# A change to a kernel

A Trainium2 kernel in Tile for eight cores. Each change is traced through the code before it is run; then its result is given, and at the end why.

## The inputs

From the reference program:

~~~python
kernel_name = 'mk_macaron_d1_jaxref_r8_f5131b'
~~~

The reference program's inputs, by name, type and shape, before any split over the cores:

~~~text
L0_attn_hidden_states: bfloat16 [4, 512, 256]
L0_attn_w_qkv: bfloat16 [768, 256]
L0_attn_w_o: bfloat16 [256, 256]
L0_ffn_Wg: bfloat16 [256, 8]
L0_ffn_w1: bfloat16 [8, 256, 1024]
L0_ffn_w2: bfloat16 [8, 1024, 256]
~~~

## The kernel

This version passes the check below.

~~~python
import ml_dtypes
import numpy as np
import concourse.bass as bass
import concourse.tile as tile
from concourse import mybir
from concourse.libnrt import (
    CoreAddress,
    get_dma_mask_from_physical,
    logical_to_physical_core_id,
)
F32 = mybir.dt.float32
BF = mybir.dt.bfloat16
ALU = mybir.AluOpType
AF = mybir.ActivationFunctionType
AX = mybir.AxisListType
E = 8
NS = 88
TS = 7 * NS
PIECES = [(q, min(128, TS - q)) for q in range(0, TS, 128)] + [(TS, NS)]
CAP = 640.0
NEG = -30000.0
def input_shard_spec():
    return {"L0_attn_hidden_states": (("core_a", "core_b"), None, None)}
def _tables():
    p = np.arange(128)
    us = (p[:, None] < p[None, :]).astype(np.float32)
    tri = np.where(p[None, :] <= p[:, None], 0.0, NEG)
    j = np.arange(NS)[None, :]
    bf = np.concatenate(
        [
            np.eye(128),
            1024.0 * np.eye(128) - us,
            tri,
            j - p[:, None],
            j - p[:, None] - 128,
            -np.ones((128, 128)),
            np.ones((128, 128)),
        ],
        axis=1,
    )
    core = np.zeros((8, 128, 44), np.float32)
    for c in range(8):
        b, h = c // 2, c % 2
        own = [4 * b + h, 4 * b + 3 - h]
        glob = [4 * (r // 2) + (r % 2 if t == 0 else 3 - r % 2) for r in range(8) for t in range(2)]
        for t in range(2):
            core[c, :, t * 16 : (t + 1) * 16] = [
                float(g < own[t] and not (t == 1 and g == own[0])) for g in glob
            ]
        core[c, :, 32] = h
        core[c, :, 33] = 1 - h
        core[c, :, 34] = 0.0 if h else NEG
        core[c, :, 35] = NEG if h else 0.0
        core[c, :, 36] = -((p % 32) == 16).astype(np.float32)
        core[c, :, 37] = p
        core[c, :, 38] = p + 128
        core[c, :, 39] = 1e-5
    return bf.astype(ml_dtypes.bfloat16), core
def _route(arm, rank):
    dst = logical_to_physical_core_id(arm.logical - arm.logical % 8 + rank, arm.node_id_4)
    a = CoreAddress.from_physical(dst)
    return dict(pid=a.pnc, routing_id=a.rid, dma_engine_mask=get_dma_mask_from_physical(arm.pa.phys, dst))
def kernel(tc: tile.TileContext, ins: dict, outs: list) -> None:
    nc = tc.nc
    x_d = ins["L0_attn_hidden_states"]
    wqkv_d = ins["L0_attn_w_qkv"]
    wo_d = ins["L0_attn_w_o"]
    wg_d = ins["L0_ffn_Wg"]
    w1_d = ins["L0_ffn_w1"]
    w2_d = ins["L0_ffn_w2"]
    out = outs[0]
    tb_np, core_np = _tables()
    tb_d = nc.inline_tensor(tb_np, name="tb")
    core_d = nc.inline_tensor(core_np, name="coretab")
    V, S, P, G = nc.vector, nc.scalar, nc.tensor, nc.gpsimd
    from contextlib import ExitStack
    with ExitStack() as st:
        const = st.enter_context(tc.sbuf_pool(name="const", bufs=1))
        wk = st.enter_context(tc.sbuf_pool(name="wk", bufs=2))
        ps = st.enter_context(tc.psum_pool(name="ps", bufs=1))
        def pA(shape, dt=F32):
            return ps.tile(shape, dt, tag="A", bufs=6, name="pA")
        def pC(shape, dt=F32):
            return ps.tile(shape, dt, tag="C", bufs=2, name="pC")
        fin = const.tile([128, 8, 2, 256], BF, name="fin")
        cntR = [const.tile([1, 8, 16], F32, name=f"cntR{i}") for i in range(2)]
        recvT = const.tile([128, 2, 256], BF, name="recvT")
        wB = [const.tile([128, 2048], BF, name=f"wB{e}") for e in range(E)]
        cc = st.enter_context(
            tc.collective(
                replica_groups=[list(range(8))],
                shared_outs=[fin[:], cntR[0][:], cntR[1][:], recvT[:]] + [w[:] for w in wB[2:]],
                sems=13,
            )
        )
        S.preload_act_table_set("natural_log_exp_and_others")
        pid = nc.sync.partition_id()
        h = pid % 2
        xt = const.tile([128, 2, 256], BF, name="xt")
        nc.sync.dma_start(xt[:, 0, :], x_d[0, bass.ds(h * 128, 128), :])
        nc.sync.dma_start(xt[:, 1, :], x_d[0, bass.ds(384 - h * 128, 128), :])
        tb = const.tile([128, tb_np.shape[1]], BF, name="tb")
        nc.scalar.dma_start(tb[:], tb_d[:, :])
        wg = const.tile([128, 2, E], BF, name="wg")
        nc.scalar.dma_start(wg[:], wg_d[:, :].rearrange("(c p) e -> p c e", p=128))
        ct = const.tile([128, 44], F32, name="ct")
        wA = [const.tile([128, 2048], BF, name=f"wA{e}") for e in range(E)]
        w1 = [[w[e][:, 0:1024].rearrange("p (c f) -> p c f", c=2) for w in (wA, wB)] for e in range(E)]
        w2 = [[w[e][:, 1024:2048].rearrange("p (k d) -> p k d", k=4) for w in (wA, wB)] for e in range(E)]
        wqkv = const.tile([128, 6, 256], BF, name="wqkv")
        wo = const.tile([128, 2, 256], BF, name="wo")
        loads = []
        def load(eng, e, own, hh):
            half = hh if own == 0 else 1 - hh
            loads.append(eng.dma_start(w1[e][own], w1_d[e, :, bass.ds(half * 512, 512)].rearrange("(c p) f -> p c f", p=128)))
            loads.append(eng.dma_start(w2[e][own], w2_d[e, bass.ds(half * 512, 512), :].rearrange("(k p) d -> p k d", p=128)))
        load(nc.sync, 0, 0, h)
        load(nc.sync, 0, 1, h)
        load(nc.sync, 1, 0, h)
        nc.sync.dma_start(ct[:], core_d[bass.ds(pid, 1), :, :].rearrange("o p f -> (o p) f"))
        load(nc.sync, 2, 0, h)
        load(nc.sync, 1, 1, h)
        for e in range(3, E):
            load(nc.sync, e, 0, h)
        for k in range(12, len(loads)):
            tc.add_manual_dep(
                loads[k].ins,
                loads[k - 3].ins.name,
                mybir.DependencyInfo(mybir.DependencyClass.Sync, mybir.DependencyReason.DATA),
                reason="leave the queues free for the sends",
            )
        def load_attention(after):
            for d in (
                nc.sync.dma_start(wqkv[:], wqkv_d[:, :].rearrange("(a p) f -> p a f", p=128)),
                nc.sync.dma_start(wo[:], wo_d[:, :].rearrange("(a p) f -> p a f", p=128)),
            ):
                tc.add_manual_dep(
                    d.ins,
                    after.ins.name,
                    mybir.DependencyInfo(mybir.DependencyClass.Sync, mybir.DependencyReason.DATA),
                    reason="behind the expert weights",
                )
        def send_weights(es):
            for arm in tc.SwitchCoreId([mybir.EngineType.Pool], n=128):
                rt = _route(arm, (arm.logical % 8) ^ 1)
                for e in es:
                    cc.remote_dma(wB[e][:], wA[e][:], remote_sem=cc.sems[5 + e], **rt)
                for e in es:
                    cc.wait_inc(cc.sems[5 + e], bin(rt["dma_engine_mask"]).count("1"), acquire=[wB[e][:]])
        ident = tb[:, 0:128]
        A0 = tb[:, 128:256]
        tri = tb[:, 256:384]
        iota = [tb[:, 384 + t * NS : 384 + (t + 1) * NS] for t in range(2)]
        o = 384 + 2 * NS
        nones = tb[:, o : o + 128]
        ones = tb[:, o + 128 : o + 256]
        eps = const.tile([128, 1], F32, name="eps")
        V.memset(eps[:], 1e-5)
        limit = const.tile([1, 1], F32, name="limit")
        V.memset(limit[:], 256.0 - NS)
        onesf = const.tile([1, 128], F32, name="onesf")
        V.memset(onesf[:], 1.0)
        ncs = const.tile([128, E], F32, name="ncs")
        pcs = pC([128, E])
        for c in range(2):
            P.matmul(pcs[:], lhsT=nones, rhs=wg[:, c, :], start=c == 0, stop=c == 1)
        V.tensor_copy(ncs[:], pcs[:])
        wqp = const.tile([128, 2, 4, 128], BF, name="wqp")
        wkp = const.tile([128, 2, 4, 128], BF, name="wkp")
        wvT = const.tile([128, 2, 256], BF, name="wvT")
        woT = const.tile([128, 2, 256], BF, name="woT")
        va = const.tile([128, 4, 16, 17], BF, name="va")
        Mp = const.tile([128, 4, 4, 4, 32], BF, name="Mp")
        rep = [const.tile([128, 2, 8], F32, name=f"rep{i}") for i in range(2)]
        V.memset(wqp[:], 0.0)
        for i in range(2):
            V.memset(rep[i][:], 3.0e38)
        V.memset(wkp[:], 0.0)
        V.memset(va[:, :, :, 16:17], 1.0)
        V.memset(Mp[:], 0.0)
        def order(first, then):
            tc.add_manual_dep(
                then.ins,
                first.ins.name,
                mybir.DependencyInfo(mybir.DependencyClass.NoSync, mybir.DependencyReason.DATA),
                reason="program order",
            )
        def warm(n, first=None):
            if n:
                pw = pA([128, 512])
                for _ in range(n):
                    m = P.matmul(pw[:], lhsT=wqp[:, 0, 0, :], rhs=wqp[:, 0, :, :], start=True, stop=True)
                    if first is not None:
                        order(first, m)
        def stats():
            mv = wk.tile([128, 2, 2], F32, name="mv")
            rs = wk.tile([128, 2], F32, name="rs")
            def one(t, src):
                stt = wk.tile([128, 6], F32, name="stt")
                V.bn_stats(stt[:], src)
                V.bn_aggr(mv[:, t, :], stt[:])
                S.activation(rs[:, t : t + 1], mv[:, t, 1:2], AF.Ln, bias=eps)
                S.activation(rs[:, t : t + 1], rs[:, t : t + 1], AF.Exp, scale=-0.5)
            return mv, rs, one
        def normalise(t, src, dst, mv, rs):
            return V.tensor_scalar(dst[:, t, :], src[:, t, :], mv[:, t, 0:1], rs[:, t : t + 1], ALU.subtract, ALU.mult)
        def transpose_tile(t, src, dst, copy):
            pt = pA([128, 2, 128], BF)
            for c in range(2):
                P.transpose(pt[:, c, :], src[:, t, c * 128 : (c + 1) * 128], ident)
            copy(dst[:, :, t * 128 : (t + 1) * 128], pt[:])
        def moe_start():
            xT = wk.tile([128, 2, 256], BF, name="xT")
            plg = pA([128, 2, E])
            lg = wk.tile([128, 2, E], F32, name="lg")
            mv, rs, one = stats()
            plast = [None]
            def tile_(t, xb, src):
                transpose_tile(t, xb, xT, S.copy)
                for c in range(2):
                    plast[0] = P.matmul(plg[:, t, :], lhsT=xT[:, c, t * 128 : (t + 1) * 128], rhs=wg[:, c, :], start=c == 0, stop=c == 1)
                one(t, src)
                V.scalar_tensor_tensor(lg[:, t, :], ncs[:], mv[:, t, 0:1], plg[:, t, :], ALU.mult, ALU.add)
            return lg, mv, rs, tile_, plast
        def moe(i, xb, x_res, finish, hooks, start):
            T = f"m{i}"
            lg, mv, rs, _, plast = start
            warm(3, plast[0])
            mx = wk.tile([128, 2, 8], F32, name="mx")
            lgr = wk.tile([128, 2, E], F32, name="lgr")
            un = wk.tile([128, 2, E], BF, name="un")
            xn = wk.tile([128, 2, 256], BF, name="xn")
            for t in range(2):
                V.max(mx[:, t, :], lg[:, t, :])
            V.tensor_copy(rep[i][:, :, 0:2], mx[:, :, 0:2])
            for t in range(2):
                V.match_replace(lgr[:, t, :], rep[i][:, t, :], lg[:, t, :], -3.0e38)
            sel = V.tensor_scalar(un[:], lgr[:], -2.9e38, None, ALU.is_gt)
            for t in range(2):
                order(sel, normalise(t, xb, xn, mv, rs))
            pcum = pA([128, 3, 2, E])
            P.matmul(pcum[:, 0, 0, :], lhsT=A0, rhs=un[:, 0, :], start=True, stop=True)
            P.matmul(pcum[:, 0, 1, :], lhsT=A0, rhs=un[:, 1, :], start=True, stop=False)
            P.matmul(pcum[:, 0, 1, :], lhsT=nones, rhs=un[:, 0, :], start=False, stop=True)
            P.matmul(pcum[0:1, 1, :, :], lhsT=nones[:, 0:1], rhs=un[:], start=True, stop=True)
            for t in range(2):
                P.matmul(pcum[0:1, 2, 0, :], lhsT=nones[:, 0:1], rhs=un[:, t, :], start=t == 0, stop=t == 1)
            rk = wk.tile([128, 2, E], BF, name="rk")
            V.tensor_copy(rk[:], pcum[:, 0, :, :])
            warm(2)
            cnt = const.tile([1, 16], F32, name="cnt" + T)
            S.activation(cnt[:], pcum[0:1, 1, :, :].rearrange("p t e -> p (t e)"), AF.Copy, bias=128.0)
            over = const.tile([1, E + 1], F32, name="over" + T)
            S.activation(over[:, 0:E], pcum[0:1, 2, 0, :], AF.Relu, bias=limit[:], accum_out=over[:, E : E + 1])
            flag = nc.values_load(over[:, E : E + 1].bitcast(mybir.dt.int32))
            inc = cc.remote_dma_broadcast_einops(cntR[i][:], cnt[:], remote_sem=cc.sems[i], repeat="R p f -> S p R f")
            cc.wait_inc(cc.sems[i], inc, acquire=[cntR[i][:]])
            Gh = wk.tile([128, 2, E, NS], BF, name="Gh", bufs=1)
            for q in range(2):
                for t in range(2):
                    onehot = V.tensor_tensor(
                        Gh[:, t, q * 4 : q * 4 + 4, :],
                        iota[t].unsqueeze(1).to_broadcast([128, 4, NS]),
                        rk[:, t, q * 4 : q * 4 + 4].unsqueeze(2).to_broadcast([128, 4, NS]),
                        ALU.is_equal,
                    )
            W = V if i == 0 else G
            if "sends" in hooks:
                hooks["sends"]()
            xg = wk.tile([128, 2, E, NS], BF, name="xg", bufs=1)
            for q in range(2):
                for c in range(2):
                    pg = pA([128, 4, NS])
                    for t in range(2):
                        P.matmul(pg[:], lhsT=xn[:, t, c * 128 : (c + 1) * 128], rhs=Gh[:, t, q * 4 : q * 4 + 4, :], start=t == 0, stop=t == 1)
                    if c == 0:
                        S.copy(xg[:, c, q * 4 : q * 4 + 4, :], pg[:])
                    else:
                        V.tensor_copy(xg[:, c, q * 4 : q * 4 + 4, :], pg[:])
            ex = wk.tile([128, 2, E], F32, name="ex")
            sm = wk.tile([128, 2], F32, name="sm")
            W.tensor_tensor(ex[:], lg[:], mx[:, :, 0:1].to_broadcast([128, 2, E]), ALU.subtract)
            for t in range(2):
                S.activation(ex[:, t, :], ex[:, t, :], AF.Exp, scale=rs[:, t : t + 1], accum_out=sm[:, t : t + 1])
            gate = wk.tile([128, 2, E], F32, name="gate")
            lpos = wk.tile([128, 2, E], F32, name="lpos")
            gpos = wk.tile([128, 2, E], F32, name="gpos")
            pr = wk.tile([1, 2, E, 16], F32, name="pr")
            def gates():
                order(onehot, V.reciprocal(sm[:], sm[:]))
                W.tensor_tensor(gate[:], ex[:], sm[:].unsqueeze(2).to_broadcast([128, 2, E]), ALU.mult)
                W.tensor_scalar(gate[:], gate[:], 0.5, None, ALU.mult)
                W.tensor_tensor(lpos[:], rk[:], ct[:, 37:39].unsqueeze(2).to_broadcast([128, 2, E]), ALU.add)
                for t in range(2):
                    W.tensor_tensor(
                        pr[:, t, :, :],
                        cntR[i][:].rearrange("o r (t e) -> o e (r t)", e=E),
                        ct[0:1, t * 16 : (t + 1) * 16].unsqueeze(1).to_broadcast([1, E, 16]),
                        ALU.mult,
                    )
            NP = len(PIECES)
            ysb = [wk.tile([128, 256], BF, name=f"ysb{p}", bufs=1) for p in range(NP)]
            GT = wk.tile([128, 2, NP, 128], BF, name="GT", bufs=1)
            yT = wk.tile([128, 2, TS], BF, name="yT", bufs=1)
            hTs = {}
            last = [None]
            def up(e, hf):
                if hf == 0:
                    hTs[e] = wk.tile([128, 8, NS], BF, name="hT", bufs=3)
                ph = pA([128, 4, NS])
                for f in range(4):
                    for c in range(2):
                        P.matmul(ph[:, f, :], lhsT=w1[e][hf][:, c, f * 128 : f * 128 + 128], rhs=xg[:, c, e, :], start=c == 0, stop=c == 1)
                if hf == 0:
                    last[0] = S.activation(hTs[e][:, 0:4, :], ph[:], AF.Relu)
                else:
                    V.tensor_scalar(hTs[e][:, 4:8, :], ph[:], 0.0, None, ALU.max)
            def down(e):
                py = pA([128, 2, NS])
                for c in range(2):
                    for f in range(8):
                        P.matmul(py[:, c, :], lhsT=w2[e][f // 4][:, f % 4, c * 128 : (c + 1) * 128], rhs=hTs[e][:, f, :], start=f == 0, stop=f == 7)
                S.copy(yT[:, :, e * NS : (e + 1) * NS], py[:])
            def turn(p):
                q, n = PIECES[p]
                py = pA([128, 2, 128], BF)
                for c in range(2):
                    P.transpose(py[0:n, c, :], yT[:, c, q : q + n], ident)
                V.tensor_copy(ysb[p][0:n, :], py[0:n, :, :].rearrange("s c d -> s (c d)"))
            def down_last(e):
                py = pA([NS, 256])
                for f in range(8):
                    P.matmul(py[:], lhsT=hTs[e][:, f, :], rhs=w2[e][f // 4][:, f % 4, :], start=f == 0, stop=f == 7)
                S.copy(ysb[NP - 1][0:NS, :], py[:])
            acc = [None, None]
            Gw = wk.tile([128, 2, E, NS], BF, name="Gw", bufs=1)
            def weights():
                off = wk.tile([1, 16], F32, name="off")
                V.tensor_reduce(off[:], pr[:].rearrange("o t e k -> o (t e) k"), AX.X, ALU.add)
                poff = pA([128, 2, E])
                P.matmul(poff[:].rearrange("p t e -> p (t e)"), lhsT=onesf[:], rhs=off[:], start=True, stop=True)
                V.tensor_tensor(gpos[:], poff[:], lpos[:], ALU.add)
                V.scalar_tensor_tensor(gate[:], gpos[:], CAP, gate[:], ALU.is_lt, ALU.mult)
            def gweights(t, q):
                Q = slice(q * 4, q * 4 + 4)
                W.tensor_tensor(Gw[:, t, Q, :], Gh[:, t, Q, :], gate[:, t, Q].unsqueeze(2).to_broadcast([128, 4, NS]), ALU.mult)
            def gtrans(t, ps_):
                pgt = pA([128, len(ps_), 128], BF)
                G2 = Gw[:, t, :, :].rearrange("p e s -> p (e s)")
                n = 128 if ps_[-1] < NP - 1 else NS
                for j, p in enumerate(ps_):
                    q = PIECES[p][0]
                    P.transpose(pgt[0:n, j, :], G2[:, q : q + n], ident)
                S.copy(GT[0:n, t, ps_[0] : ps_[-1] + 1, :], pgt[0:n, :, :])
            def combine(p):
                n = PIECES[p][1]
                for t in range(2):
                    if acc[t] is None:
                        acc[t] = pC([128, 256])
                    P.matmul(acc[t][:], lhsT=GT[0:n, t, p, :], rhs=ysb[p][0:n, :], start=p == 0, stop=p == NP - 1)
            def overflow():
                with tc.If(flag > 0):
                    xnT = wk.tile([128, 2, 256], BF, name="xnT", bufs=1)
                    for t in range(2):
                        transpose_tile(t, xn, xnT, S.copy)
                    mk = wk.tile([128, 2, E], F32, name="mk", bufs=1)
                    V.tensor_scalar(mk[:], lpos[:], NS - 0.5, None, ALU.is_gt)
                    V.tensor_tensor(mk[:], mk[:], gate[:], ALU.mult)
                    ov = wk.tile([1, E], F32, name="ov", bufs=1)
                    V.scalar_tensor_tensor(ov[:], iota[0][0:1, 0:E], 1.0 / 1024, over[:, 0:E], ALU.mult, ALU.add)
                    om = wk.tile([1, 8], F32, name="om", bufs=1)
                    oi = wk.tile([1, 8], mybir.dt.uint32, name="oi", bufs=1)
                    V.max(om[:], ov[:])
                    V.max_index(oi[:], om[:], ov[:])
                    og = wk.tile([1, E], F32, name="og", bufs=1)
                    oc = wk.tile([1, 1], F32, name="oc", bufs=1)
                    on = wk.tile([1, 1], mybir.dt.int32, name="on", bufs=1)
                    V.tensor_scalar(og[:], over[:, 0:E], 0.5, None, ALU.is_gt)
                    V.tensor_reduce(oc[:], og[:], AX.X, ALU.add)
                    V.tensor_copy(on[:], oc[:])
                    count = nc.values_load(on[:], min_val=0, max_val=E)
                    with tc.For_i(0, count, 1) as k:
                        e = nc.values_load(
                            oi[:, bass.ds(k, 1)].bitcast(mybir.dt.int32),
                            engines=[mybir.EngineType.SP, mybir.EngineType.DVE],
                            min_val=0,
                            max_val=E - 1,
                        )
                        u1 = wk.tile([128, 2, 1024], BF, name="u1", bufs=1)
                        u2 = wk.tile([128, 8, 256], BF, name="u2", bufs=1)
                        nc.sync.dma_start(u1[:], w1_d[bass.ds(e, 1), :, :].rearrange("o (c p) f -> p (o c) f", p=128))
                        nc.sync.dma_start(u2[:], w2_d[bass.ds(e, 1), :, :].rearrange("o (k p) d -> p (o k) d", p=128))
                        me = wk.tile([128, 2], F32, name="me", bufs=1)
                        V.tensor_copy(me[:].unsqueeze(2), mk[:, :, bass.ds(e, 1)])
                        hO = wk.tile([128, 8, 256], BF, name="hO", bufs=1)
                        for q in range(4):
                            ph = pA([128, 2, 256])
                            for f in range(2):
                                for c in range(2):
                                    P.matmul(ph[:, f, :], lhsT=u1[:, c, (q * 2 + f) * 128 : (q * 2 + f + 1) * 128], rhs=xnT[:, c, :], start=c == 0, stop=c == 1)
                            S.activation(hO[:, q * 2 : q * 2 + 2, :], ph[:], AF.Relu)
                        for t in range(2):
                            py = pA([128, 256])
                            for f in range(8):
                                P.matmul(py[:], lhsT=hO[:, f, t * 128 : (t + 1) * 128], rhs=u2[:, f, :], start=f == 0, stop=f == 7)
                            yO = wk.tile([128, 256], BF, name="yO", bufs=1)
                            S.activation(yO[:], py[:], AF.Copy, scale=me[:, t : t + 1])
                            P.matmul(acc[t][:], lhsT=ident, rhs=yO[:], start=False, stop=True, skip_group_check=True)
            late = i == 0
            GW, TA, TB, C0 = (2, 3, 5, 5) if late else (0, 2, 3, 4)
            todo = []
            done = 0
            up(0, 0)
            up(0, 1)
            for e in range(E):
                if e + 1 < E:
                    up(e + 1, 0)
                    if not late:
                        up(e + 1, 1)
                if e == 0:
                    gates()
                if e >= C0:
                    for p in todo:
                        combine(p)
                    todo = []
                while done < NP - 1 and PIECES[done][0] + PIECES[done][1] <= e * NS:
                    turn(done)
                    todo.append(done)
                    done += 1
                if e + 1 < E:
                    down(e)
                else:
                    down_last(e)
                if late and e + 1 < E:
                    up(e + 1, 1)
                if e == GW:
                    weights()
                    gweights(0, 0)
                    if not late:
                        gweights(1, 0)
                        gweights(0, 1)
                        gweights(1, 1)
                elif late and GW < e < GW + 4:
                    gweights(*[None, (1, 0), (0, 1), (1, 1)][e - GW])
                if e == TA:
                    gtrans(0, [0, 1])
                    gtrans(1, [0, 1])
                if e == TB:
                    gtrans(0, [2, 3, 4])
                    gtrans(1, [2, 3, 4])
                    gtrans(0, [5])
                    gtrans(1, [5])
                if e in hooks:
                    hooks[e](last[0])
            for p in todo:
                combine(p)
            combine(NP - 1)
            overflow()
            for t in range(2):
                finish(t, acc[t])
        def attn_weights(js):
            for j in js:
                dst = (wqp, wkp, wvT, woT)[j]
                pt = pA([128, 2, 256], BF)
                for c in range(2):
                    for a in range(2):
                        src = wo[:, a, :] if j == 3 else wqkv[:, j * 2 + a, :]
                        P.transpose(pt[:, c, a * 128 : (a + 1) * 128], src[:, c * 128 : (c + 1) * 128], ident)
                if j < 2:
                    dv = dst[:].rearrange("p c g (r j) -> p (c g r) j", j=32)[:, :, 0:16]
                    sv = pt[:].rearrange("p c (n j) -> p (c n) j", j=16)
                    if j == 0:
                        S.mul(dv, sv, 0.25)
                    else:
                        S.copy(dv, sv)
                else:
                    S.copy(dst[:], pt[:])
        x1 = const.tile([128, 2, 256], F32, name="x1")
        mv1, rs1, one1 = stats()
        def fin1(t, acc):
            V.tensor_tensor(x1[:, t, :], acc[:], xt[:, t, :], ALU.add)
            one1(t, x1[:, t, :])
        with tc.manual_schedule(engines={mybir.EngineType.Pool}):
            start = moe_start()
            for t in range(2):
                start[3](t, xt, xt[:, t, :])
            moe(0, xt, xt, fin1, {"sends": lambda: send_weights(range(2, E)), 5: load_attention}, start)
        xn1 = const.tile([128, 2, 256], BF, name="xn1")
        xn1T = const.tile([128, 2, 256], BF, name="xn1T")
        lo, hi = (0, 1), (2, 3)
        def bias(rs_, pool=None):
            pb = {}
            for r in rs_:
                pb[r] = (pool or pA)([128, 4, 128])
                P.matmul(pb[r][:], lhsT=ident, rhs=tri.unsqueeze(1).to_broadcast([128, 4, 128]), start=True, stop=False, skip_group_check=True)
            return pb
        attn_weights((0, 1))
        pb0 = bias(lo, pC)
        warm(4)
        for t in range(2):
            normalise(t, x1, xn1, mv1, rs1)
            transpose_tile(t, xn1, xn1T, S.copy if t == 0 else V.tensor_copy)
        for arm in tc.SwitchCoreId([mybir.EngineType.Pool], n=128):
            rt = _route(arm, (arm.logical % 8) ^ 1)
            cc.remote_dma(recvT[:], xn1T[:], remote_sem=cc.sems[2], **rt)
            cc.wait_inc(cc.sems[2], bin(rt["dma_engine_mask"]).count("1"), acquire=[recvT[:]])
        qT = const.tile([128, 4, 256], BF, name="qT")
        kT = const.tile([128, 4, 4, 128], BF, name="kT")
        negone = ct[:, 36:37]
        def kproj(half, gg):
            srcT = xn1T if half == 0 else recvT
            pk = pA([128, 2, 256])
            for g2 in range(2):
                for c in range(2):
                    P.matmul(pk[:, g2, :], lhsT=wkp[:, c, gg * 2 + g2, :], rhs=srcT[:, c, :], start=c == 0, stop=c == 1)
            dk = kT[:, gg * 2 : gg * 2 + 2, half * 2 : half * 2 + 2, :].rearrange("p g t k -> p g (t k)")
            if half == 0:
                V.tensor_scalar(dk, pk[:], negone, None, ALU.add)
            else:
                S.activation(dk, pk[:], AF.Identity, bias=negone)
        def vproj(half):
            srcT = xn1T if half == 0 else recvT
            pv = pA([128, 2, 256])
            for t in range(2):
                for c in range(2):
                    P.matmul(pv[:, t, :], lhsT=srcT[:, c, t * 128 : (t + 1) * 128], rhs=wvT[:, c, :], start=c == 0, stop=c == 1)
            S.copy(va[:, half * 2 : half * 2 + 2, :, 0:16], pv[:].rearrange("p t (n j) -> p t n j", j=16))
        def qproj(gg):
            pq = pA([128, 2, 256])
            for g2 in range(2):
                for c in range(2):
                    P.matmul(pq[:, g2, :], lhsT=wqp[:, c, gg * 2 + g2, :], rhs=xn1T[:, c, :], start=c == 0, stop=c == 1)
            S.copy(qT[:, gg * 2 : gg * 2 + 2, :], pq[:])
        for gg in range(2):
            kproj(0, gg)
            qproj(gg)
        attn_weights((2, 3))
        X_, Y_ = slice(0, 128), slice(128, 256)
        mT = const.tile([128, 4, 4], F32, name="mT")
        qV = const.tile([128, 4, 128], BF, name="qV")
        kV = const.tile([128, 4, 128], BF, name="kV")
        vaV = const.tile([128, 16, 17], BF, name="vaV")
        hp = nc.gpsimd.partition_id() % 2
        vK = 3 - hp
        vQ = (1 - hp) * 128
        G.tensor_copy(qV[:], qT[:, :, bass.ds(vQ, 128)])
        def smax(dst, rs_, lq, kt_, pb=None):
            masked = pb is not None
            if not masked:
                pb = {r: pA([128, 4, 128]) for r in rs_}
            for g in range(4):
                for r in rs_:
                    R = slice(32 * r, 32 * r + 32)
                    P.matmul(pb[r][:, g, :], lhsT=lq(R, g), rhs=kt_(R, g), start=not masked, stop=(g == 3) if masked else True, skip_group_check=masked)
            for r in rs_:
                V.tensor_reduce(dst(r), pb[r][:], AX.X, ALU.max)
        def qaug(n, src):
            pm = pA([128, 4, 128], BF)
            for g in range(4):
                P.transpose(pm[:, g, :], Mp[:, n, g, :, :].rearrange("p r j -> p (r j)"), ident)
            dst = const.tile([128, 4, 128], BF, name=f"qa{n}")
            V.tensor_tensor(dst[:], pm[:], src, ALU.add)
            return dst
        def spass(rs_, kt_, qa, masked):
            pst = {r: pA([128, 4, 128]) for r in rs_}
            for g in range(4):
                for r in rs_:
                    R = slice(32 * r, 32 * r + 32)
                    P.matmul(pst[r][:, g, :], lhsT=kt_(R, g), rhs=qa[R, g, :], start=True, stop=True)
            res = {}
            for r in rs_:
                PT = wk.tile([128, 4, 128], BF, name="PT", bufs=8)
                S.activation(PT[:], pst[r][:], AF.Exp)
                if masked:
                    G.affine_select(PT[:], PT[:], pattern=[[0, 4], [1, 128]], compare_op=ALU.is_ge, fill=0.0, base=0, channel_multiplier=-1)
                res[r] = PT
            return res
        def pv(o, pts):
            for r in pts[0][0]:
                for g in range(4):
                    hd = 4 * g + r
                    for n, (PT, vrow) in enumerate(pts):
                        P.matmul(o[:, hd, :], lhsT=PT[r][:, g, :], rhs=vrow(hd), start=n == 0, stop=n == len(pts) - 1)
        def kt(n):
            return lambda R, g: kT[R, g, n, :]
        def qt(sl):
            return lambda R, g: qT[R, g, sl]
        def vrow(n):
            return lambda hd: va[:, n, hd, :]
        def mdst(n):
            return lambda r: Mp[:, n, :, r, 16]
        kVf = lambda R, g: kV[R, g, :]
        qVf = lambda R, g: qV[R, g, :]
        mY = lambda r: mT[:, :, r]
        smax(mdst(1), lo, qt(Y_), kt(1), pb0)
        smax(mdst(1), hi, qt(Y_), kt(1), bias(hi))
        smax(mY, lo, qt(Y_), kt(0))
        kproj(1, 0)
        smax(mY, hi, qt(Y_), kt(0))
        kproj(1, 1)
        G.tensor_copy(kV[:].unsqueeze(2), kT[:, :, bass.ds(vK, 1), :])
        V.tensor_tensor(Mp[:, 1, :, :, 16], Mp[:, 1, :, :, 16], mT[:], ALU.max)
        smax(mdst(0), lo, qt(X_), kt(0), bias(lo))
        vproj(0)
        qaY = qaug(1, qT[:, :, Y_])
        smax(mdst(0), hi, qt(X_), kt(0), bias(hi))
        y0 = spass(lo, kt(0), qaY, False)
        y1 = spass(lo, kt(1), qaY, True)
        smax(mdst(2), lo, qVf, kVf)
        vproj(1)
        G.tensor_copy(vaV[:].unsqueeze(1), va[:, bass.ds(vK, 1), :, :])
        qaX = qaug(0, qT[:, :, X_])
        y2 = spass(hi, kt(0), qaY, False)
        smax(mdst(2), hi, qVf, kVf)
        oY = pC([128, 16, 17])
        pv(oY, [(y0, vrow(0)), (y1, vrow(1))])
        y3 = spass(hi, kt(1), qaY, True)
        smax(mY, lo, qt(Y_), kt(2))
        xlo = spass(lo, kt(0), qaX, True)
        qaV = qaug(2, qV[:])
        pv(oY, [(y2, vrow(0)), (y3, vrow(1))])
        smax(mY, hi, qt(Y_), kt(2))
        oS = const.tile([128, 2, 16, 17], F32, name="oS")
        oW = const.tile([128, 2, 16, 17], F32, name="oW")
        xhi = spass(hi, kt(0), qaX, True)
        S.copy(oS[:, 1, :, :], oY[:])
        vlo = spass(lo, kVf, qaV, False)
        vhi = spass(hi, kVf, qaV, False)
        oX = pC([128, 16, 17])
        pv(oX, [(xlo, vrow(0))])
        V.tensor_tensor(mT[:], mT[:], Mp[:, 1, :, :, 16], ALU.max)
        V.scalar_tensor_tensor(Mp[:, 3, :, :, 16], Mp[:, 2, :, :, 16], ct[:, 35:36], mT[:], ALU.add, ALU.max)
        qaP = qaug(3, qT[:, :, Y_])
        mX = const.tile([128, 4, 4], F32, name="mX")
        V.scalar_tensor_tensor(mX[:], Mp[:, 2, :, :, 16], ct[:, 34:35], Mp[:, 0, :, :, 16], ALU.add, ALU.max)
        al = const.tile([128, 4, 4, 4], F32, name="al")
        V.tensor_tensor(al[:, 0, :, :], Mp[:, 0, :, :, 16], mX[:], ALU.subtract)
        V.tensor_tensor(al[:, 1, :, :], Mp[:, 1, :, :, 16], Mp[:, 3, :, :, 16], ALU.subtract)
        V.scalar_tensor_tensor(al[:, 2, :, :], Mp[:, 2, :, :, 16], ct[:, 34:35], mX[:], ALU.add, ALU.subtract)
        V.scalar_tensor_tensor(al[:, 3, :, :], Mp[:, 2, :, :, 16], ct[:, 35:36], Mp[:, 3, :, :, 16], ALU.add, ALU.subtract)
        pv(oX, [(xhi, vrow(0))])
        S.activation(al[:], al[:], AF.Exp)
        plo = spass(lo, kt(2), qaP, False)
        S.copy(oS[:, 0, :, :], oX[:])
        oV = pC([128, 16, 17])
        pv(oV, [(vlo, lambda hd: vaV[:, hd, :])])
        phi = spass(hi, kt(2), qaP, False)
        pv(oV, [(vhi, lambda hd: vaV[:, hd, :])])
        def scaled(eng, dst, src, n):
            eng.tensor_tensor(dst, src, al[:, n, :, :].rearrange("p g r -> p (g r)").unsqueeze(2).to_broadcast([128, 16, 17]), ALU.mult)
        attn = const.tile([128, 2, 256], BF, name="attn")
        rc = const.tile([128, 2, 16], F32, name="rc")
        attnT = const.tile([128, 2, 256], BF, name="attnT")
        x2 = const.tile([128, 2, 256], F32, name="x2")
        x2b = const.tile([128, 2, 256], BF, name="x2b")
        start2 = moe_start()
        def project(t):
            V.reciprocal(rc[:, t, :], oS[:, t, :, 16])
            V.tensor_tensor(
                attn[:, t, :].rearrange("p (n j) -> p n j", j=16), oS[:, t, :, 0:16], rc[:, t, :].unsqueeze(2).to_broadcast([128, 16, 16]), ALU.mult
            )
            transpose_tile(t, attn, attnT, S.copy)
            pos[t] = pA([128, 256])
            for c in range(2):
                P.matmul(pos[t][:], lhsT=attnT[:, c, t * 128 : (t + 1) * 128], rhs=woT[:, c, :], start=c == 0, stop=c == 1)
        pos = [None, None]
        scaled(G, oS[:, 1, :, :], oS[:, 1, :, :], 1)
        scaled(G, oS[:, 0, :, :], oS[:, 0, :, :], 0)
        scaled(V, oW[:, 0, :, :], oV[:], 2)
        V.tensor_tensor(oS[:, 0, :, :], oS[:, 0, :, :], oW[:, 0, :, :], ALU.add)
        scaled(V, oW[:, 1, :, :], oV[:], 3)
        V.tensor_tensor(oS[:, 1, :, :], oS[:, 1, :, :], oW[:, 1, :, :], ALU.add)
        oP = pC([128, 16, 17])
        pv(oP, [(plo, vrow(2))])
        pv(oP, [(phi, vrow(2))])
        project(0)
        V.tensor_tensor(oS[:, 1, :, :], oP[:], oS[:, 1, :, :], ALU.add)
        project(1)
        for t in range(2):
            V.tensor_tensor(x2b[:, t, :], pos[t][:], x1[:, t, :], ALU.add)
            start2[3](t, x2b, x2b[:, t, :])
        for t in range(2):
            V.tensor_tensor(x2[:, t, :], pos[t][:], x1[:, t, :], ALU.add)
        G.memset(fin[:, 1:8, :, :], 0.0)
        def fin2(t, acc):
            V.tensor_tensor(fin[:, 0, t, :], acc[:], x2[:, t, :], ALU.add)
            for arm in tc.SwitchCoreId([mybir.EngineType.Pool], n=128):
                r = arm.logical % 8
                if r:
                    cc.remote_dma(fin[:, r, t, :], fin[:, 0, t, :], remote_sem=cc.sems[3 + t], **_route(arm, 0))
                else:
                    tot = 0
                    for q in range(1, 8):
                        src = logical_to_physical_core_id(arm.logical + q, arm.node_id_4)
                        tot += bin(get_dma_mask_from_physical(src, arm.pa.phys)).count("1")
                    cc.wait_inc(cc.sems[3 + t], tot, acquire=[fin[:, :, t, :]])
        moe(1, x2b, x2, fin2, {}, start2)
        ov = out[:, :, :].rearrange("b (t p) d -> p b t d", p=128)
        for t in range(2):
            with tc.If(pid == 0):
                for hh in range(2):
                    tt = hh if t == 0 else 3 - hh
                    nc.sync.dma_start(ov[:, :, tt, :], fin[:, hh::2, t, :])
~~~

## The check

Each version is built for the chip and then run in the instruction-level simulator with its race detector on. The run must end, and the outputs must be finite and agree with the reference within bounds. A version can fail by a data race, a semaphore race, a deadlock, NaN or inf, wrong values, a read of memory that it has not written, or a refusal by the build. The simulator fills memory that was never written with NaN and refuses most reads of bytes that still belong to an earlier tile. Tile gives a tile its slot at its first write; tiles of one tag take their slots in the order in which the code first writes them, while other ready work may be reordered; a deadlock over slots is found when the kernel is built. The race detector takes semaphore waits and drains, with what follows from them, as order. Queue order serves between TensorE's matmuls and transposes, except in the row-tile case below; on another engine it does not order a compute instruction's write after an earlier compute instruction's read, whatever the distance. It also counts as data races, when nothing orders them, two engines on one PSUM bank and 32-partition quadrant, reads included; two matmuls from different row tiles of one tiling mode into one bank and quadrant; and two Pool instructions in which different Q7 cores both read or both write the same 16 partitions, the cores being counted from each operand's start partition. A wait on an engine's compute instruction covers its earlier compute instructions. Most reads of SBUF or PSUM bytes last written under another tensor's name are refused, padding included.

## Change 1, to the kernel above

~~~diff
--- before.py
+++ after.py
@@ -15,6 +15,7 @@
 AX = mybir.AxisListType
 E = 8
 NS = 88
+HOT = 2
 TS = 7 * NS
 PIECES = [(q, min(128, TS - q)) for q in range(0, TS, 128)] + [(TS, NS)]
 CAP = 640.0
@@ -78,8 +79,16 @@
         const = st.enter_context(tc.sbuf_pool(name="const", bufs=1))
         wk = st.enter_context(tc.sbuf_pool(name="wk", bufs=2))
         ps = st.enter_context(tc.psum_pool(name="ps", bufs=1))
+        turns = {}
+        def bank(ring, shape, dt):
+            k = turns[ring] = turns.get(ring, -1) + 1
+            return ps.tile(shape, dt, tag=f"A{ring[k % len(ring)]}", bufs=1, name="pA")
         def pA(shape, dt=F32):
-            return ps.tile(shape, dt, tag="A", bufs=6, name="pA")
+            return bank((0, 1, 2, 3, 4, 5), shape, dt)
+        def pM(shape, dt=F32):
+            return bank((0, 1, 2), shape, dt)
+        def pX(shape, dt=F32):
+            return bank((3, 4, 5), shape, dt)
         def pC(shape, dt=F32):
             return ps.tile(shape, dt, tag="C", bufs=2, name="pC")
         fin = const.tile([128, 8, 2, 256], BF, name="fin")
@@ -458,7 +467,7 @@
             overflow()
             for t in range(2):
                 finish(t, acc[t])
-        def attn_weights(js):
+        def attn_weights(js, pA=pA):
             for j in js:
                 dst = (wqp, wkp, wvT, woT)[j]
                 pt = pA([128, 2, 256], BF)
@@ -507,7 +516,7 @@
         qT = const.tile([128, 4, 256], BF, name="qT")
         kT = const.tile([128, 4, 4, 128], BF, name="kT")
         negone = ct[:, 36:37]
-        def kproj(half, gg):
+        def kproj(half, gg, pA=pA):
             srcT = xn1T if half == 0 else recvT
             pk = pA([128, 2, 256])
             for g2 in range(2):
@@ -518,7 +527,7 @@
                 V.tensor_scalar(dk, pk[:], negone, None, ALU.add)
             else:
                 S.activation(dk, pk[:], AF.Identity, bias=negone)
-        def vproj(half):
+        def vproj(half, pA=pA):
             srcT = xn1T if half == 0 else recvT
             pv = pA([128, 2, 256])
             for t in range(2):
@@ -534,7 +543,6 @@
         for gg in range(2):
             kproj(0, gg)
             qproj(gg)
-        attn_weights((2, 3))
         X_, Y_ = slice(0, 128), slice(128, 256)
         mT = const.tile([128, 4, 4], F32, name="mT")
         qV = const.tile([128, 4, 128], BF, name="qV")
@@ -544,43 +552,53 @@
         vK = 3 - hp
         vQ = (1 - hp) * 128
         G.tensor_copy(qV[:], qT[:, :, bass.ds(vQ, 128)])
-        def smax(dst, rs_, lq, kt_, pb=None):
-            masked = pb is not None
-            if not masked:
-                pb = {r: pA([128, 4, 128]) for r in rs_}
+        def scores(rs_, lq, kt_, masked=False, pb=None):
+            if pb is None:
+                pb = bias(rs_, pM) if masked else {r: pM([128, 4, 128]) for r in rs_}
             for g in range(4):
                 for r in rs_:
                     R = slice(32 * r, 32 * r + 32)
                     P.matmul(pb[r][:, g, :], lhsT=lq(R, g), rhs=kt_(R, g), start=not masked, stop=(g == 3) if masked else True, skip_group_check=masked)
+            return pb
+        def top(pb, dst, *rs_):
             for r in rs_:
                 V.tensor_reduce(dst(r), pb[r][:], AX.X, ALU.max)
-        def qaug(n, src):
-            pm = pA([128, 4, 128], BF)
+        def turn_max(n):
+            pm = pM([128, 4, 128], BF)
             for g in range(4):
                 P.transpose(pm[:, g, :], Mp[:, n, g, :, :].rearrange("p r j -> p (r j)"), ident)
+            return pm
+        def qaug(n, pm, src):
             dst = const.tile([128, 4, 128], BF, name=f"qa{n}")
             V.tensor_tensor(dst[:], pm[:], src, ALU.add)
             return dst
         def spass(rs_, kt_, qa, masked):
-            pst = {r: pA([128, 4, 128]) for r in rs_}
+            pst = {r: pX([128, 4, 128]) for r in rs_}
             for g in range(4):
                 for r in rs_:
                     R = slice(32 * r, 32 * r + 32)
                     P.matmul(pst[r][:, g, :], lhsT=kt_(R, g), rhs=qa[R, g, :], start=True, stop=True)
             res = {}
             for r in rs_:
-                PT = wk.tile([128, 4, 128], BF, name="PT", bufs=8)
+                PT = wk.tile([128, 4, 128], BF, name="PT", bufs=10)
                 S.activation(PT[:], pst[r][:], AF.Exp)
                 if masked:
                     G.affine_select(PT[:], PT[:], pattern=[[0, 4], [1, 128]], compare_op=ALU.is_ge, fill=0.0, base=0, channel_multiplier=-1)
                 res[r] = PT
             return res
+        class Acc:
+            def __init__(self):
+                self.bank = pC([128, 512])
+                self.o = self.bank[:, 0:272].rearrange("p (n j) -> p n j", j=17)
+            def hot(self, n):
+                for _ in range(n):
+                    P.matmul(self.bank[:, 272:512], lhsT=wqp[:, 0, 0, :], rhs=wqp[:, 0, :, :].rearrange("p g r -> p (g r)")[:, 0:240], start=True, stop=True, skip_group_check=True)
         def pv(o, pts):
             for r in pts[0][0]:
                 for g in range(4):
                     hd = 4 * g + r
                     for n, (PT, vrow) in enumerate(pts):
-                        P.matmul(o[:, hd, :], lhsT=PT[r][:, g, :], rhs=vrow(hd), start=n == 0, stop=n == len(pts) - 1)
+                        P.matmul(o.o[:, hd, :], lhsT=PT[r][:, g, :], rhs=vrow(hd), start=n == 0, stop=n == len(pts) - 1)
         def kt(n):
             return lambda R, g: kT[R, g, n, :]
         def qt(sl):
@@ -592,60 +610,88 @@
         kVf = lambda R, g: kV[R, g, :]
         qVf = lambda R, g: qV[R, g, :]
         mY = lambda r: mT[:, :, r]
-        smax(mdst(1), lo, qt(Y_), kt(1), pb0)
-        smax(mdst(1), hi, qt(Y_), kt(1), bias(hi))
-        smax(mY, lo, qt(Y_), kt(0))
-        kproj(1, 0)
-        smax(mY, hi, qt(Y_), kt(0))
-        kproj(1, 1)
-        G.tensor_copy(kV[:].unsqueeze(2), kT[:, :, bass.ds(vK, 1), :])
-        V.tensor_tensor(Mp[:, 1, :, :, 16], Mp[:, 1, :, :, 16], mT[:], ALU.max)
-        smax(mdst(0), lo, qt(X_), kt(0), bias(lo))
-        vproj(0)
-        qaY = qaug(1, qT[:, :, Y_])
-        smax(mdst(0), hi, qt(X_), kt(0), bias(hi))
-        y0 = spass(lo, kt(0), qaY, False)
-        y1 = spass(lo, kt(1), qaY, True)
-        smax(mdst(2), lo, qVf, kVf)
-        vproj(1)
-        G.tensor_copy(vaV[:].unsqueeze(1), va[:, bass.ds(vK, 1), :, :])
-        qaX = qaug(0, qT[:, :, X_])
-        y2 = spass(hi, kt(0), qaY, False)
-        smax(mdst(2), hi, qVf, kVf)
-        oY = pC([128, 16, 17])
-        pv(oY, [(y0, vrow(0)), (y1, vrow(1))])
-        y3 = spass(hi, kt(1), qaY, True)
-        smax(mY, lo, qt(Y_), kt(2))
-        xlo = spass(lo, kt(0), qaX, True)
-        qaV = qaug(2, qV[:])
-        pv(oY, [(y2, vrow(0)), (y3, vrow(1))])
-        smax(mY, hi, qt(Y_), kt(2))
         oS = const.tile([128, 2, 16, 17], F32, name="oS")
         oW = const.tile([128, 2, 16, 17], F32, name="oW")
-        xhi = spass(hi, kt(0), qaX, True)
-        S.copy(oS[:, 1, :, :], oY[:])
-        vlo = spass(lo, kVf, qaV, False)
-        vhi = spass(hi, kVf, qaV, False)
-        oX = pC([128, 16, 17])
-        pv(oX, [(xlo, vrow(0))])
-        V.tensor_tensor(mT[:], mT[:], Mp[:, 1, :, :, 16], ALU.max)
-        V.scalar_tensor_tensor(Mp[:, 3, :, :, 16], Mp[:, 2, :, :, 16], ct[:, 35:36], mT[:], ALU.add, ALU.max)
-        qaP = qaug(3, qT[:, :, Y_])
         mX = const.tile([128, 4, 4], F32, name="mX")
-        V.scalar_tensor_tensor(mX[:], Mp[:, 2, :, :, 16], ct[:, 34:35], Mp[:, 0, :, :, 16], ALU.add, ALU.max)
         al = const.tile([128, 4, 4, 4], F32, name="al")
-        V.tensor_tensor(al[:, 0, :, :], Mp[:, 0, :, :, 16], mX[:], ALU.subtract)
-        V.tensor_tensor(al[:, 1, :, :], Mp[:, 1, :, :, 16], Mp[:, 3, :, :, 16], ALU.subtract)
-        V.scalar_tensor_tensor(al[:, 2, :, :], Mp[:, 2, :, :, 16], ct[:, 34:35], mX[:], ALU.add, ALU.subtract)
-        V.scalar_tensor_tensor(al[:, 3, :, :], Mp[:, 2, :, :, 16], ct[:, 35:36], Mp[:, 3, :, :, 16], ALU.add, ALU.subtract)
-        pv(oX, [(xhi, vrow(0))])
-        S.activation(al[:], al[:], AF.Exp)
-        plo = spass(lo, kt(2), qaP, False)
-        S.copy(oS[:, 0, :, :], oX[:])
-        oV = pC([128, 16, 17])
-        pv(oV, [(vlo, lambda hd: vaV[:, hd, :])])
-        phi = spass(hi, kt(2), qaP, False)
-        pv(oV, [(vhi, lambda hd: vaV[:, hd, :])])
+        ET = mybir.EngineType
+        with tc.manual_schedule(engines={ET.PE, ET.DVE, ET.Activation, ET.Pool}):
+            p = scores(lo, qt(Y_), kt(1), True, pb0)
+            top(p, mdst(1), *lo)
+            p = scores(hi, qt(Y_), kt(1), True)
+            top(p, mdst(1), *hi)
+            attn_weights((2, 3), pX)
+            p = scores(lo, qt(Y_), kt(0))
+            top(p, mY, *lo)
+            p = scores(hi, qt(Y_), kt(0))
+            kproj(1, 0, pX)
+            kproj(1, 1, pX)
+            vproj(0, pX)
+            vproj(1, pX)
+            G.tensor_copy(kV[:].unsqueeze(2), kT[:, :, bass.ds(vK, 1), :])
+            G.tensor_copy(vaV[:].unsqueeze(1), va[:, bass.ds(vK, 1), :, :])
+            top(p, mY, *hi)
+            V.tensor_tensor(Mp[:, 1, :, :, 16], Mp[:, 1, :, :, 16], mT[:], ALU.max)
+            p = scores(lo, qt(X_), kt(0), True)
+            pm = turn_max(1)
+            top(p, mdst(0), 0)
+            qaY = qaug(1, pm, qT[:, :, Y_])
+            top(p, mdst(0), 1)
+            y0 = spass(lo, kt(0), qaY, False)
+            p = scores(hi, qt(X_), kt(0), True)
+            top(p, mdst(0), *hi)
+            y1 = spass(lo, kt(1), qaY, True)
+            oY = Acc()
+            oY.hot(HOT)
+            p = scores(lo, qVf, kVf)
+            pm = turn_max(0)
+            top(p, mdst(2), 0)
+            qaX = qaug(0, pm, qT[:, :, X_])
+            top(p, mdst(2), 1)
+            y2 = spass(hi, kt(0), qaY, False)
+            oY.hot(HOT)
+            p = scores(hi, qVf, kVf)
+            top(p, mdst(2), *hi)
+            y3 = spass(hi, kt(1), qaY, True)
+            oY.hot(HOT)
+            pv(oY, [(y0, vrow(0)), (y1, vrow(1))])
+            p = scores(lo, qt(Y_), kt(2))
+            pm = turn_max(2)
+            top(p, mY, 0)
+            qaV = qaug(2, pm, qV[:])
+            top(p, mY, 1)
+            xlo = spass(lo, kt(0), qaX, True)
+            oY.hot(HOT)
+            p = scores(hi, qt(Y_), kt(2))
+            top(p, mY, *hi)
+            V.tensor_tensor(mT[:], mT[:], Mp[:, 1, :, :, 16], ALU.max)
+            V.scalar_tensor_tensor(Mp[:, 3, :, :, 16], Mp[:, 2, :, :, 16], ct[:, 35:36], mT[:], ALU.add, ALU.max)
+            pv(oY, [(y2, vrow(0)), (y3, vrow(1))])
+            xhi = spass(hi, kt(0), qaX, True)
+            oY.hot(HOT)
+            S.copy(oS[:, 1, :, :], oY.o)
+            oX = Acc()
+            vlo = spass(lo, kVf, qaV, False)
+            oX.hot(HOT)
+            pv(oX, [(xlo, vrow(0))])
+            vhi = spass(hi, kVf, qaV, False)
+            oX.hot(HOT)
+            pm = turn_max(3)
+            V.scalar_tensor_tensor(mX[:], Mp[:, 2, :, :, 16], ct[:, 34:35], Mp[:, 0, :, :, 16], ALU.add, ALU.max)
+            V.tensor_tensor(al[:, 0, :, :], Mp[:, 0, :, :, 16], mX[:], ALU.subtract)
+            V.tensor_tensor(al[:, 1, :, :], Mp[:, 1, :, :, 16], Mp[:, 3, :, :, 16], ALU.subtract)
+            qaP = qaug(3, pm, qT[:, :, Y_])
+            V.scalar_tensor_tensor(al[:, 2, :, :], Mp[:, 2, :, :, 16], ct[:, 34:35], mX[:], ALU.add, ALU.subtract)
+            V.scalar_tensor_tensor(al[:, 3, :, :], Mp[:, 2, :, :, 16], ct[:, 35:36], Mp[:, 3, :, :, 16], ALU.add, ALU.subtract)
+            pv(oX, [(xhi, vrow(0))])
+            S.activation(al[:], al[:], AF.Exp)
+            plo = spass(lo, kt(2), qaP, False)
+            S.copy(oS[:, 0, :, :], oX.o)
+            oV = Acc()
+            oV.hot(HOT)
+            pv(oV, [(vlo, lambda hd: vaV[:, hd, :])])
+            pv(oV, [(vhi, lambda hd: vaV[:, hd, :])])
+            phi = spass(hi, kt(2), qaP, False)
         def scaled(eng, dst, src, n):
             eng.tensor_tensor(dst, src, al[:, n, :, :].rearrange("p g r -> p (g r)").unsqueeze(2).to_broadcast([128, 16, 17]), ALU.mult)
         attn = const.tile([128, 2, 256], BF, name="attn")
@@ -666,15 +712,15 @@
         pos = [None, None]
         scaled(G, oS[:, 1, :, :], oS[:, 1, :, :], 1)
         scaled(G, oS[:, 0, :, :], oS[:, 0, :, :], 0)
-        scaled(V, oW[:, 0, :, :], oV[:], 2)
+        scaled(V, oW[:, 0, :, :], oV.o, 2)
         V.tensor_tensor(oS[:, 0, :, :], oS[:, 0, :, :], oW[:, 0, :, :], ALU.add)
-        scaled(V, oW[:, 1, :, :], oV[:], 3)
+        scaled(V, oW[:, 1, :, :], oV.o, 3)
         V.tensor_tensor(oS[:, 1, :, :], oS[:, 1, :, :], oW[:, 1, :, :], ALU.add)
-        oP = pC([128, 16, 17])
+        oP = Acc()
         pv(oP, [(plo, vrow(2))])
         pv(oP, [(phi, vrow(2))])
         project(0)
-        V.tensor_tensor(oS[:, 1, :, :], oP[:], oS[:, 1, :, :], ALU.add)
+        V.tensor_tensor(oS[:, 1, :, :], oP.o, oS[:, 1, :, :], ALU.add)
         project(1)
         for t in range(2):
             V.tensor_tensor(x2b[:, t, :], pos[t][:], x1[:, t, :], ALU.add)
~~~

### Trace

1. Hunks in order.
   - Adds `HOT = 2`.
   - Replaces the shared PSUM tag "A" with `bufs=6` by six tags A0..A5 with `bufs=1`. `bank()` picks the tag from a per-ring counter when the tile is created. `pA` turns over all six, `pM` over A0–A2, `pX` over A3–A5.
   - `attn_weights`, `kproj` and `vproj` take a pool argument. `attn_weights((2, 3))` moves later.
   - `smax` and `qaug` are split into `scores`/`top` and `turn_max`/`qaug`. PT goes from 8 to 10 bufs. `Acc` holds a [128,512] C bank with `hot` matmuls in columns 272:512.
   - The attention body is reordered under `manual_schedule` for PE, DVE, Activation and Pool.
   - `oV[:]` and `oP[:]` become `oV.o` and `oP.o`.

2. PSUM space. A0..A5 are six banks with one buffer each, and tag C has 2, so 8 banks. `pC([128, 512])` in fp32 is 2048 bytes, exactly one bank. The Trainium skill gives 8 banks of 2 KiB per partition, so it fits.

3. Does the `pM` ring ever reuse a bank before its former tile is finished in code order?
   - Masked hi(1): A0, A1, then `top`. Y·kt0 lo: A2, A0, then `top`. Y·kt0 hi: A1, A2, with `top(p, mY, *hi)` before the next `scores`.
   - X lo: A0, A1. `turn_max(1)`: A2. Both `top` calls and `qaug` precede X hi on A0, A1.
   - V lo: A2, A0; `turn_max(0)`: A1; V hi: A2, A0 after both tops.
   - Y·kt2 lo: A1, A2; `turn_max(2)`: A0; hi: A1, A2; `turn_max(3)`: A0 after `qaV`.
   
   Every earlier tile's last reader stands before the new first write, so this ring makes no cycle.

4. The `pX` ring. `attn_weights` takes A3, A4. `kproj` takes A5, A3. `vproj` takes A4, A5. Each `spass` takes two more. In every case the evacuating copy or Exp follows the matmuls in the same function call, before the next allocation. Closed by `S.activation(PT[:], pst[r][:], AF.Exp)` within `spass`.

5. PT with 10 bufs. y0..y3 take 8 and xlo takes 2. `xhi` and `vlo` reuse y0's and y1's slots after `pv(oY, [(y0...`. `vhi` and `plo` reuse y2's and y3's after `pv(oY, [(y2...`. `phi` reuses xlo's after `pv(oX, [(xlo...`. No wait points forward. The growth is 2 × 1 KiB per partition.

6. Do `hot` matmuls with `start=True` spoil accumulation in the bank? They clear `has_written` bits over the bank, per the Trainium skill. A head's pair in `pv` (n = 0, then n = 1) is issued back to back, with no `hot` call inside the loop. Finished heads keep their data, since only bits are cleared. The operand `wqp` was zeroed and then filled by `attn_weights((0, 1))`. Nothing reads columns 272:512. No loss.

7. The C ring. `pb0` holds two C banks, read by the first `top`. `oY`, `oX`, `oV` and `oP` follow. `oV` takes oY's slot after `S.copy(oS[:, 1, :, :], oY.o)`, and `oP` takes oX's after `S.copy(oS[:, 0, :, :], oX.o)`. Order holds.

8. Tags fixed at creation matter for any tile that is created early and used late. `moe_start` has `plg = pA([128, 2, E])`, while its writes come in `tile_`. For the first call, plg has index k. `transpose_tile` for t=0 and t=1 takes k+1 and k+2. `warm` takes k+3, after plg's last read in the t=1 call. Harmless there.

9. Second call: `start2 = moe_start()` stands before `project(0)`. Let plg have counter k on the six-bank ring. The later `pA` calls, in order:
   - `project(0)`: `pt` k+1, `pos[0]` k+2.
   - `project(1)`: `pt` k+3, `pos[1]` k+4.
   - loop t=0: `start2[3]` calls `transpose_tile`, `pt` k+5.
   - loop t=1: `transpose_tile`, `pt` k+6.
   
   Between them, `oP = Acc()` uses `pC`, `scaled` uses no PSUM tile, and `pM`/`pX` have their own counters. So (k+6) % 6 = k % 6: the t=1 transpose tile has the same tag as plg, and that tag has one buffer.

10. Is plg already released by then? At t=0 the line `plast[0] = P.matmul(plg[:, t, :], ...` makes plg's first write, and it takes the bank. At t=1 the first action is `transpose_tile(t, xb, xT, S.copy)`, whose transposes write the new `pt` of the same tag. That write needs plg released, and a release depends on all of plg's accessors. These include the t=1 matmul into `plg[:, 1, :]` and `V.scalar_tensor_tensor(lg[:, t, :], ..., plg[:, t, :], ...)`.
   
    The t=1 matmul reads `xT[:, c, 128:256]`, which `copy(dst[...], pt[:])` fills from that very `pt`. So pt waits for plg, plg for the matmul, the matmul for xT, and xT for pt.

11. Could reordering break the cycle? The edges are data dependences plus the single slot. This section is outside the manual schedule, but first writes within a tag keep code order, plg before pt. Were they swapped, the code's `plg[:, 0, :]` would still precede. Under the old tag "A" with 6 slots, plg took a slot only at its first write, and pt could take any free one of the other five, so the cycle did not exist.

12. Other `pA` holders. `pos[0]` (k+2) and `pos[1]` (k+4) are read again for `x2` after the loop, but k+5 and k+6 do not touch their tags. moe 1's `warm` is k+7, the tag of a finished `pt`. The next, pcum at k+8, shares `pos[0]`'s tag, whose x2 read precedes it in code. Not a cycle.

13. Weighing. The attention section's rings close in order, and `hot` is benign. The collision of plg and the second `x2b` transpose on one single-buffer tag is certain on every schedule and is met while slots are allocated during the build. The forecast is a slot deadlock reported before anything runs.

Verdict before the run: it deadlocks (chance of passing: 3 in 100).

### Result

The version deadlocked.

~~~text
concourse.bass_interp.DeadlockException: Deadlock detected!
Tile pA_3175 (needed by I-3176, InstMatmult from kernel.py::219) is waiting for a slot of tag 'A3' of pool 'ps' (bufs=1); all of that tag's slots are held by pA_3115.
If the tiles on a line above must be live at the same time, raise bufs= for their tag or give some of them another tag.
Core 0, ins I-3177, InstMatmult from kernel.py::219 deadlocked waiting for instruction I-3176, InstMatmult from kernel.py::219 to start in instruction I-3177
Core 0, ins I-3178, InstTensorCopy from kernel.py::220 deadlocked waiting for instruction I-3177, InstMatmult from kernel.py::219 to complete in instruction I-3178
Core 0, ins I-3178, InstTensorCopy from kernel.py::220 deadlocked waiting for instruction I-3176, InstMatmult from kernel.py::219 to complete in instruction I-3178
Core 0, ins I-3179, InstMatmult from kernel.py::230 deadlocked waiting for instruction I-3178, InstTensorCopy from kernel.py::220 to complete in instruction I-3179
Core 0, ins I-3180, InstMatmult from kernel.py::230 deadlocked waiting for instruction I-3178, InstTensorCopy from kernel.py::220 to complete in instruction I-3180
Core 0, ins I-3180, InstMatmult from kernel.py::230 deadlocked waiting for instruction I-3179, InstMatmult from kernel.py::230 to start in instruction I-3180
Core 0, ins I-3186, InstTensorScalarPtr from kernel.py::232 deadlocked waiting for instruction I-3180, InstMatmult from kernel.py::230 to complete in instruction I-3186
Core 0, ins I-3191, InstMatmult from kernel.py::201 deadlocked waiting for instruction I-3180, InstMatmult from kernel.py::230 to start in instruction I-3191
Core 0, ins I-3192, InstMatmult from kernel.py::201 deadlocked waiting for instruction I-3191, InstMatmult from kernel.py::201 to start in instruction I-3192
Core 0, ins I-3192, InstMatmult from kernel.py::201 deadlocked waiting for instruction I-3180
~~~

## Trying a fix

Steps 9 and 10 found it: likely pA_3115 is plg of `start2`, and pA_3175 the t=1 transpose tile of tag 'A3'. I-3176 waits for that slot, I-3180 for the copy I-3178. Creating plg with `pC` removes it from the six-bank turn in both calls.

~~~diff
--- before.py
+++ after.py
@@ -221,5 +221,5 @@
         def moe_start():
             xT = wk.tile([128, 2, 256], BF, name="xT")
-            plg = pA([128, 2, E])
+            plg = pC([128, 2, E])
             lg = wk.tile([128, 2, E], F32, name="lg")
             mv, rs, one = stats()
~~~

Tag C has two slots chosen at the first write. The second plg is written after oP and can take oV's slot once both `scaled` reads end; its last reader precedes acc in code. Beside the first plg only pcs and later acc matter. The bank total stays 8. The shortened A turn leaves pcum on the tag of `pos[0]`, after its x2 read. The remaining risk is a hidden race or slot fault in the reordered attention. Chance of passing: 82 in 100.

The patched version passed the check.

The pass confirms that the slot cycle is gone and, as far as the check reaches, that no hidden fault remained in the reordered attention; the patched version was not run on a chip. The patch cures the fault. It puts `plg` among the C tiles, so the second `plg` may wait for `oV`'s reads. By the count, creating `plg` inside `tile_` at t=0 would also separate the tags.

## Why change 1 failed

A tile keeps its slot until all its accessors are done, so a later tile of the same single-buffer tag must not feed one of them. The fault comes from `turns[ring]` in `bank()`, which fixes the tag at the call, before `plg` is written. Before the change, six slots shared one tag and the transpose tile could take any free one.

On a chip. The build stops while the instructions are being ordered, so no program exists and nothing reaches a chip.

The trace in hindsight. The forecast was right. Step 9 decided it: "(k+6) % 6 = k % 6" puts `plg` and the t=1 transpose on one tag, and step 10 closes the loop. The trace left k open; counted from the first `plg` as 0, the second is 63, and 63 mod 6 gives 3, hence A3. The deciding steps 9 and 10 hold. Step 9's "`scaled` uses no PSUM tile" holds only in that it allocates none, since two of its calls read `oV.o`; the count is unaffected. Step 11's sentence on a swap does not hold: if the t=1 transpose tile took the slot first, it could be copied out and released before `plg` was written, and there would be no cycle. The fixed order of first writes within a tag rules that out, as the same step says. The pass of the patched version settles the doubts over the `pM` and `pX` rings, the `hot` matmuls and PT's ten slots as far as the check reaches. The trace named no second fault, and the run showed none.

To carry over. When a shared tag with several slots is split into single-buffer tags dealt out in turn at creation, count the turns taken while each long-lived tile is still in use. If a later tile comes round to its tag and one of the remaining accessors has to come after that tile's first write, by data or by a fixed engine order, the build deadlocks.
